# A change to a kernel

A Trainium2 kernel in raw Bass. Each change is traced through the code before it is run; then its result is given, and at the end why.

## The inputs

From the reference program:

~~~python
kernel_name = 'mk_xattn_ffn_d1_seqx_r8_828e6c'
~~~

The reference program's inputs, by name, type and shape:

~~~text
x: float32 [64, 128, 128]
ctx_768: float32 [64, 77, 96]
L0_xattn_q_w: float32 [128, 128]
L0_xattn_q_b: float32 [128]
L0_xattn_kv_w: float32 [96, 256]
L0_xattn_kv_b: float32 [256]
L0_xattn_proj_w: float32 [128, 128]
L0_xattn_proj_b: float32 [128]
L0_ffn_gamma: float32 [128]
L0_ffn_beta: float32 [128]
L0_ffn_router_w: float32 [8, 128]
L0_ffn_W1: float32 [8, 128, 512]
L0_ffn_W2: float32 [8, 512, 128]
~~~

## The kernel

This version passes the check below. Parts that the changes do not touch are left out, as marked.

~~~python
from contextlib import ExitStack
import concourse.bass as bass
from concourse import mybir
F = mybir.dt.float32
R = mybir.dt.float32r
U32 = mybir.dt.uint32
ALU = mybir.AluOpType
ACT = mybir.ActivationFunctionType
AX = mybir.AxisListType
NB, S, D = 64, 128, 128
CS, CD = 77, 96
H, HD = 16, 8
E, FF = 8, 512
NC = NB // 4
TC = 4 * S
KC = 4 * CS
SCALE = float(HD) ** -0.5
EPS = 1e-5
TEMP = 1.5
class Queue:
    def __init__(self, sems):
        self.items, self.sems, self.seen = [], sems, {}
    def wait(self, name, value):
        if value > self.seen.get(name, 0):
            self.seen[name] = value
            self.items.append((name, value))
    def do(self, fn, sem=None, n=1):
        self.items.append((fn, sem, n))
        if sem is not None:
            self.sems.count[sem] = self.sems.count.get(sem, 0) + n
    def emit(self, eng):
        for it in self.items:
            if isinstance(it[0], str):
                eng.wait_ge(self.sems[it[0]], it[1])
            else:
                ins = it[0](eng)
                if it[1] is not None:
                    ins.then_inc(self.sems[it[1]], it[2])
class Sems:
    def __init__(self, nc, ctx):
        self.nc, self.ctx, self.count, self.made = nc, ctx, {}, {}
    def __getitem__(self, name):
        if name not in self.made:
            self.made[name] = self.ctx.enter_context(self.nc.semaphore("s_" + name))
        return self.made[name]
class Banks:
    def __init__(self, name, tiles):
        self.name, self.tiles, self.n = name, tiles, 0
    def take(self, q):
        k = self.n
        self.n += 1
        slot, use = k % len(self.tiles), k // len(self.tiles)
        q.wait(f"{self.name}{slot}", use)
        return self.tiles[slot], f"{self.name}{slot}"
class InOrder(Banks):
    def take(self, q):
        k = self.n
        self.n += 1
        q.wait(self.name, k - len(self.tiles) + 1)
        return self.tiles[k % len(self.tiles)], self.name
def xattn_moe(nc, x, ctx_in, qw, qb, kw, kb, vw, vb, pw, pb, gam, bet, rwT, W1, W2, ident, sel, one24, iota, out):
    st = ExitStack()
    with st:
        sems = Sems(nc, st)
        pe, act, dve, pool, sp = (Queue(sems) for _ in range(5))
        def sbt(ctx, name, shape, dt=F):
            return ctx.enter_context(nc.sbuf_tensor(name, shape, dt))
        xres = nc.dram_tensor("xres", (NC, 128, 512), F, kind="Internal").ap()
        wsc = nc.dram_tensor("wsc", (NC, 32, 128), F, kind="Internal").ap()
        xnT = sbt(st, "xnT", [128, NC * TC])
        idf = sbt(st, "idf", [128, 128])
        sa = ExitStack()
        nm_ = [0]
        def A(shape, dt=F, n=1):
            nm_[0] += 1
            ts = [sbt(sa, f"a{nm_[0]}_{i}", shape, dt) for i in range(n)]
            return ts[0] if n == 1 else ts
        selr = A([128, 16, 128], R)
        qwh, qwl, rwh, rwl = (A([128, 128], R) for _ in range(4))
        kwh, kwl = (A([CD, 128], R) for _ in range(2))
        vwf = A([CD, 128])
        pwf = A([128, 128])
        vbb = A([CS, 128])
        pbb = A([128, 128])
        cols = A([128, 8])
        iot = A([128, 4, 8])
        nhalf = A([128, 4])
        xin = A([128, 4, 128], F, 4)
        cin = A([CS, 4, CD], F, 3)
        xh = A([128, 4, 128], F, 2)
        xTh = A([128, TC], R)
        xTl = A([128, TC], R)
        cf = A([CD, KC], F, 2)
        ch, cl = A([CD, KC], R), A([CD, KC], R)
        qf = A([128, TC])
        qh, ql = A([128, TC], R), A([128, TC], R)
        kf = A([128, KC])
        kh, kl = A([128, KC], R), A([128, KC], R)
        qc = A([128, 4, 4, S], R, 2)
        kc = A([128, 4, 4, CS], R, 2)
# ... lines 101 to 103 left out
        P = A([CS, 4 * S], F, 4)
# ... lines 105 to 107 left out
        rd = A([128, 16], F, 2)
        on = A([128, 128], F, 2)
        oT = A([128, 128], F, 2)
        x1 = A([128, 4, 128], F, 3)
        hh = A([128, 4, 128], F, 2)
        zz = A([128, 4, 128], F, 2)
        xr = A([128, 4, 128], F, 2)
        stg, wst = zz, hh[0]
        bst = A([128, 3, 4, 6])
        mv = A([128, 3, 4, 2], F, 2)
        rs = A([128, 3, 4], F, 2)
        ve = A([128, 3, 4], F, 2)
        ng = A([128, 3, 4], F, 2)
        zh, zl = A([128, TC], R), A([128, TC], R)
        lg = A([8, TC])
        sm = A([128, 4, 4, 8], F, 2)
        s4 = A([128, 3, 4], F, 2)
        m8 = A([128, 4, 8], F, 2)
        i8 = A([128, 4, 8], U32, 2)
        if8 = A([128, 4, 8], F, 2)
        wd = A([128, 4, 8], F, 2)
        wts = A([32, 128], F, 2)
        pa = ExitStack()
        def pt(ctx, name, n):
            return [ctx.enter_context(nc.psum_tensor(f"{name}{i}", [128, 512], F)) for i in range(n)]
        misc, bS, bT = Banks("misc", pt(pa, "pm", 3)), Banks("bS", pt(pa, "ps", 2)), Banks("bT", pt(pa, "pt", 2))
        bO = Banks("bO", pt(pa, "po", 1))
        def load(dst, src, sem):
            sp.do(lambda e: e.dma_start(dst, src), sem, 16)
        load(idf[:, :], ident, "ld_id")
        for t, (dst, src) in enumerate(((wst[:, 0, :], qw), (wst[0:CD, 1, :], kw), (wst[:, 2, 0:8], rwT), (vwf[:, :], vw),
                                        (pwf[:, :], pw), (vbb[:, :], vb), (pbb[:, :], pb), (cols[:, 0:1], qb),
                                        (cols[:, 1:2], kb), (cols[:, 2:3], gam), (cols[:, 3:4], bet),
                                        (cols[:, 4:5], one24), (iot[:, :, :], iota))):
            load(dst, src, "ld_w")
        n_ldw = sems.count["ld_w"]
        dve.do(lambda e: e.memset(bO.tiles[0][:, :], 0.0), "c_o")
        dve.do(lambda e: e.memset(nhalf[:, :], -0.5), "c_nh")
        for i in range(2):
# ... lines 147 to 153 left out
        dve.do(lambda e: e.memset(rwl[:, :].bitcast(F), 0.0), "c_rw")
        dve.wait("ld_w", n_ldw)
        dve.wait("c_rw", 2)
        dve.do(lambda e: e.tensor_scalar(cols[:, 0:1], cols[:, 0:1], SCALE, None, ALU.mult), "c_qb")
        for hi, src, k in ((qwh[:, :], wst[:, 0, :], "qw"), (kwh[:, :], wst[0:CD, 1, :], "kw"), (rwh[:, 0:8], wst[:, 2, 0:8], "rw")):
            dve.do(lambda e, hi=hi, src=src: e.tensor_copy(hi, src), "c_hi")
        dve.wait("c_hi", 3)
        for hi, lo, src in ((qwh[:, :], qwl[:, :], wst[:, 0, :]), (kwh[:, :], kwl[:, :], wst[0:CD, 1, :]),
                            (rwh[:, 0:8], rwl[:, 0:8], wst[:, 2, 0:8])):
            dve.do(lambda e, hi=hi, lo=lo, src=src: e.tensor_tensor(lo, src, hi.bitcast(F), ALU.subtract), "c_lo")
        for g in range(4):
            if g >= 2:
                sp.wait("c_sel", g - 1)
            load(stg[g % 2][:, :, :], sel[:, 4 * g:4 * g + 4, :], f"ld_sel{g % 2}")
            act.wait(f"ld_sel{g % 2}", 16 * (g // 2 + 1))
            act.do(lambda e, g=g: e.copy(selr[:, 4 * g:4 * g + 4, :], stg[g % 2][:, :, :]), "c_sel")
        done = {}
        def LX(c):
            if c >= 4:
                sp.wait(*done[("x1", 4 * (c - 4) + 3)])
            load(xin[c % 4][:, :, :], x[4 * c:4 * c + 4].rearrange("b n d -> n b d"), f"lx{c % 4}")
            if c >= 3:
                sp.wait("cT", c - 2)
            load(cin[c % 3][:, :, :], ctx_in[4 * c:4 * c + 4].rearrange("b m d -> m b d"), f"lc{c % 3}")
        def norm_stats(c, k, src):
            b = c % 2
            def stats(*i4):
                if c >= 1:
                    dve.wait(f"mv{k}", 4 * c)
                for i in i4:
                    dve.do(lambda e, i=i: e.bn_stats(bst[:, k, i, :], src[:, i, :]), f"bst{k}")
            def aggr():
                dve.wait(f"bst{k}", 4 * c + 4)
                if c >= 2:
                    dve.wait(f"rs{k}", c - 1)
                    dve.wait(f"nm_{k}", c - 1)
                for i in range(4):
                    dve.do(lambda e, i=i: e.bn_aggr(mv[b][:, k, i, :], bst[:, k, i, :]), f"mv{k}")
                pool.wait("c_nh", 1)
                pool.wait(f"mv{k}", 4 * c + 4)
                pool.do(lambda e: e.tensor_scalar(ve[b][:, k, :], mv[b][:, k, :, 1], EPS, None, ALU.add), f"ve{k}")
                pool.do(lambda e: e.tensor_scalar(ng[b][:, k, :], mv[b][:, k, :, 0], -1.0, None, ALU.mult), f"nm_{k}")
                pool.wait(f"ve{k}", c + 1)
                pool.do(lambda e: e.tensor_tensor(rs[b][:, k, :], ve[b][:, k, :], nhalf[:, :], ALU.pow), f"rs{k}")
            return [lambda: stats(0, 1), lambda: stats(2, 3), aggr]
        def norm_apply(c, k, dst, src, sem):
            b = c % 2
            pool.wait(f"rs{k}", c + 1)
            for i in range(4):
                pool.do(lambda e, i=i: e.tensor_scalar(dst[:, i, :], src[:, i, :], ng[b][:, k, i:i + 1], rs[b][:, k, i:i + 1],
                                                       ALU.add, ALU.mult), sem)
        def XH(c):
            if c >= 2:
                pool.wait("xT", c - 1)
            pool.wait(f"lx{c % 4}", 16 * (c // 4 + 1))
            norm_apply(c, 0, xh[c % 2], xin[c % 4], "xh")
        def XP(c):
            pool.wait("ld_w", n_ldw)
            pool.wait("xh", 4 * c + 4)
            for i in range(4):
                pool.do(lambda e, i=i: e.tensor_tensor(xin[c % 4][:, i, :], xin[c % 4][:, i, :], pbb[:, :], ALU.add), "xp")
        def LN1(c):
            steps = norm_stats(c, 0, xin[c % 4])
            return [lambda: dve.wait(f"lx{c % 4}", 16 * (c // 4 + 1)) or steps[0]()] + steps[1:]
        def XH(c):
            if c >= 2:
                dve.wait("xT", c - 1)
            norm_apply(c, 0, xh[c % 2], xin[c % 4], "xh")
        def XP(c):
            pool.wait("ld_w", n_ldw)
            pool.wait("xh", 4 * c + 4)
            for i in range(4):
                pool.do(lambda e, i=i: e.tensor_tensor(xin[c % 4][:, i, :], xin[c % 4][:, i, :], pbb[:, :], ALU.add), "xp")
        def XT(c):
            pe.wait("ld_id", 16)
            pe.wait("xh", 4 * c + 4)
            t, s = misc.take(pe)
            for i in range(4):
                pe.do(lambda e, i=i: e.transpose(t[:, i * 128:(i + 1) * 128], xh[c % 2][:, i, :], idf[:, :]),
                      "xT" if i == 3 else None)
            act.wait("xT", c + 1)
            act.wait("q", c)
            act.do(lambda e: e.copy(xTh[:, :], t[:, :]), "xTh")
            dve.wait("xTh", c + 1)
            dve.do(lambda e: e.tensor_tensor(xTl[:, :], t[:, :], xTh[:, :].bitcast(F), ALU.subtract), s)
            done[("xTl", c)] = (s, sems.count[s])
        def three(pe, out, w, xs, sem):
            (wh, wl), (xh_, xl) = w, xs
            pe.do(lambda e: e.matmul(out, wl, xh_, start=True, stop=False))
            pe.do(lambda e: e.matmul(out, wh, xh_, start=False, stop=False))
            pe.do(lambda e: e.matmul(out, wh, xl, start=False, stop=True), sem)
        def QP(c):
            pe.wait("c_lo", 3)
            pe.wait(*done[("xTl", c)])
            t, s = misc.take(pe)
            three(pe, t[:, :], (qwh[:, :], qwl[:, :]), (xTh[:, :], xTl[:, :]), "q")
# ... lines 250 to 253 left out
            done[("qf", c)] = (s, sems.count[s])
        def QH(c):
            dve.wait(*done[("qf", c)])
            dve.wait("qc", 4 * c)
            dve.do(lambda e: e.tensor_copy(qh[:, :], qf[:, :]), "qh")
        def QL(c):
            dve.wait("qh", c + 1)
            dve.do(lambda e: e.tensor_tensor(ql[:, :], qf[:, :], qh[:, :].bitcast(F), ALU.subtract), "ql")
        def CT(c):
            pe.wait(f"lc{c % 3}", 16 * (c // 3 + 1))
            t, s = misc.take(pe)
            for i in range(4):
                pe.do(lambda e, i=i: e.transpose(t[0:CD, i * CS:(i + 1) * CS], cin[c % 3][:, i, :], idf[0:CS, 0:CS]),
                      "cT" if i == 3 else None)
            act.wait("cT", c + 1)
            if c >= 2:
                act.wait("v", c - 1)
            act.do(lambda e: e.copy(cf[c % 2][:, :], t[0:CD, 0:KC]), s)
            done[("cf", c)] = (s, sems.count[s])
# ... lines 273 to 276 left out
        def CL(c):
            dve.wait("ch", c + 1)
            dve.do(lambda e: e.tensor_tensor(cl[:, :], cf[c % 2][:, :], ch[:, :].bitcast(F), ALU.subtract), "cl")
# ... lines 280 to 287 left out
        def KH(c):
            dve.wait(*done[("kf", c)])
            dve.wait("kc", 4 * c)
            dve.do(lambda e: e.tensor_copy(kh[:, :], kf[:, :]), "kh")
        def KL(c):
            dve.wait("kh", c + 1)
            dve.do(lambda e: e.tensor_tensor(kl[:, :], kf[:, :], kh[:, :].bitcast(F), ALU.subtract), "kl")
        def QC(c, g):
# ... lines 296 to 300 left out
            q = act if g % 2 else dve
            q.wait("qc", 4 * c + g + 1)
            if c >= 2:
                q.wait("S", 16 * (c - 1))
# ... lines 305 to 311 left out
            done[("qc", c, g)] = (s, sems.count[s])
        def KCOMB(c, g):
# ... lines 314 to 317 left out
            pe.do(lambda e: e.matmul(t[:, 0:KC], selr[:, 12 + g, :], kl[:, :], start=False, stop=True), "kc")
            act.wait("kc", 4 * c + g + 1)
            if c >= 2:
                act.wait("T", 16 * (c - 1))
# ... lines 322 to 324 left out
                                          bias=cols[:, 4:5]), s)
            done[("kc", c, g)] = (s, sems.count[s])
        def VP(c):
            pe.wait("ld_w", n_ldw)
            t, s = misc.take(pe)
            for i in range(4):
                pe.do(lambda e, i=i: e.matmul(t[0:CS, i * 128:(i + 1) * 128], cf[c % 2][:, i * CS:(i + 1) * CS], vwf[:, :],
                                              start=True, stop=True), "v" if i == 3 else None)
            dve.wait("v", c + 1)
            dve.wait("c_v9", 2)
            if c >= 2:
                dve.wait("Og", 16 * (c - 1))
            for i in range(4):
                dve.do(lambda e, i=i: e.tensor_tensor(v9[c % 2][:, i * H:(i + 1) * H, 0:8],
                                                      t[0:CS, i * 128:(i + 1) * 128].rearrange("p (h d) -> p h d", h=H),
                                                      vbb[:, :].rearrange("p (h d) -> p h d", h=H), ALU.add),
                       s if i == 3 else "v9")
            done[("v", c)] = (s, sems.count[s])
        def KD(p):
            c, i, s = p // 2, 2 * (p % 2), p % 2
            for g in range(4):
                sp.wait(*done[("kc", c, g)])
            sp.wait("c_kd", 2)
            if p >= 2:
                sp.wait("S", 8 * (p - 1))
            for j in range(4):
                load(kd[s][32 * j:32 * j + 32, :, :, j, :].rearrange("p i g m -> p (i g) m").bitcast(F),
                     kc[c % 2][32 * j:32 * j + 32, i:i + 2, :, :].rearrange("p i g m -> p (i g) m").bitcast(F), f"kd{s}")
        def QD(p):
            c, i, s = p // 2, 2 * (p % 2), p % 2
            for g in range(4):
                sp.wait(*done[("qc", c, g)])
            sp.wait("c_qd", 2)
            if p >= 2:
                sp.wait("T", 8 * (p - 1))
            for j in range(4):
                load(qd[s][32 * j:32 * j + 32, :, :, j, :].rearrange("p i g m -> p (i g) m").bitcast(F),
                     qc[c % 2][32 * j:32 * j + 32, i:i + 2, :, :].rearrange("p i g m -> p (i g) m").bitcast(F), f"qd{s}")
        def SC(b, g):
            c, i, p = b // 4, b % 4, b // 2
            pe.wait(*done[("qc", c, g)])
            pe.wait(f"kd{p % 2}", 64 * (p // 2 + 1))
            t, f = bS.take(pe)
# ... lines 368 to 432 left out
            done[("on", b)] = (f, sems.count[f])
# ... lines 434 to 452 left out
            done[("x1", b)] = (f, sems.count[f])
        def N2(c):
            steps = norm_stats(c, 1, x1[c % 3])
            def first():
                for b in range(4 * c, 4 * c + 4):
                    dve.wait(*done[("x1", b)])
                steps[0]()
            def apply():
                pool.wait("c_lo", 3)
                if c >= 2:
                    pool.wait("xr", 4 * (c - 1))
                    pool.wait("bst2", 4 * (c - 1))
                norm_apply(c, 1, hh[c % 2], x1[c % 3], "hh")
            return [first] + steps[1:] + [None] * 5 + [apply]
        def XR(c):
            pool.wait("hh", 4 * c + 4)
            if c >= 2:
                pool.wait(f"sx{c % 2}", 16 * (c // 2))
            for i in range(4):
                pool.do(lambda e, i=i: e.tensor_tensor(xr[c % 2][:, i, :], x1[c % 3][:, i, :], hh[c % 2][:, i, :], ALU.add), "xr")
            sp.wait("xr", 4 * c + 4)
            load(xres[c], xr[c % 2][:, :, :].rearrange("p a b -> p (a b)"), f"sx{c % 2}")
        def N3(c):
            steps = norm_stats(c, 2, hh[c % 2])
            def apply():
                pool.wait("c_sel", 4)
                if c >= 2:
                    pool.wait("zT", c - 1)
                norm_apply(c, 2, zz[c % 2], hh[c % 2], "zz")
            return [lambda: dve.wait("hh", 4 * c + 4) or steps[0]()] + steps[1:] + [None] * 5 + [apply]
        def ZT(c):
            pe.wait("zz", 4 * c + 4)
            t, f = misc.take(pe)
            for i in range(4):
                pe.do(lambda e, i=i: e.transpose(t[:, i * 128:(i + 1) * 128], zz[c % 2][:, i, :], idf[:, :]),
                      "zT" if i == 3 else None)
            act.wait("zT", c + 1)
            act.do(lambda e: e.activation(xnT[:, c * TC:(c + 1) * TC], t[:, :], ACT.Identity, bias=cols[:, 3:4],
                                          scale=cols[:, 2:3]), f)
            done[("xn", c)] = (f, sems.count[f])
        def ZH(c):
            dve.wait(*done[("xn", c)])
            dve.wait("rt", c)
            dve.do(lambda e: e.tensor_copy(zh[:, :], xnT[:, c * TC:(c + 1) * TC]), "zh")
        def ZL(c):
            dve.wait("zh", c + 1)
            dve.do(lambda e: e.tensor_tensor(zl[:, :], xnT[:, c * TC:(c + 1) * TC], zh[:, :].bitcast(F), ALU.subtract), "zl")
        def RT(c):
            pe.wait("zl", c + 1)
            t, f = misc.take(pe)
            three(pe, t[:, :], (rwh[:, :], rwl[:, :]), (zh[:, :], zl[:, :]), "rt")
# ... lines 504 to 506 left out
            done[("lg", c)] = (f, sems.count[f])
        def LT(c):
            b = c % 2
            pe.wait(*done[("lg", c)])
            t, f = misc.take(pe)
            for i in range(4):
                pe.do(lambda e, i=i: e.transpose(t[:, i * 8:(i + 1) * 8], lg[:, i * 128:(i + 1) * 128], idf[0:8, 0:8]),
                      "lT" if i == 3 else None)
            v = t[:, 0:32].rearrange("p (i e) -> p i e", e=8)
            dve.wait("lT", c + 1)
            dve.do(lambda e: e.tensor_reduce(s4[b][:, 0, :], v, AX.X, ALU.max), "r1")
            done[("lgt", c)] = (v, f)
        def LS(c):
            b = c % 2
            v, f = done[("lgt", c)]
            dve.wait("r1", c + 1)
            dve.do(lambda e: e.tensor_tensor(sm[b][:, 0, :, :], v, s4[b][:, 0, :].unsqueeze(2).to_broadcast([128, 4, 8]),
                                             ALU.subtract), f)
            act.wait(f, sems.count[f])
            act.do(lambda e: e.activation(sm[b][:, 1, :, :], sm[b][:, 0, :, :], ACT.Exp, scale=1.0 / TEMP), "r2")
        def TOP(c):
            b = c % 2
            s_, r_ = sm[b], s4[b]
            def total():
                dve.wait("r2", c + 1)
                dve.do(lambda e: e.tensor_reduce(r_[:, 1, :], s_[:, 1, :, :], AX.X, ALU.add), "r3")
            def inverse():
                dve.wait("r3", c + 1)
                dve.do(lambda e: e.reciprocal(r_[:, 2, :], r_[:, 1, :]), "r4")
            def probs():
                dve.wait("r4", c + 1)
                dve.do(lambda e: e.tensor_tensor(s_[:, 2, :, :], s_[:, 1, :, :],
                                                 r_[:, 2, :].unsqueeze(2).to_broadcast([128, 4, 8]), ALU.mult), "r5")
            def sort(*i4):
                dve.wait("r5", c + 1)
                for i in i4:
                    dve.do(lambda e, i=i: e.max(m8[b][:, i, :], s_[:, 2, i, :]), "r6")
            def index(*i4):
                dve.wait("r6", 4 * c + 4)
                for i in i4:
                    dve.do(lambda e, i=i: e.max_index(i8[b][:, i, :], m8[b][:, i, :], s_[:, 2, i, :]), "r7")
            def floats():
                dve.wait("r7", 4 * c + 4)
                dve.do(lambda e: e.tensor_copy(if8[b][:, :, :], i8[b][:, :, :]), "r8")
            def equal():
                dve.wait("r8", c + 1)
                for k in range(2):
                    dve.do(lambda e, k=k: e.tensor_tensor(s_[:, 3 * k, :, :], iot[:, :, :],
                                                          if8[b][:, :, k].unsqueeze(2).to_broadcast([128, 4, 8]),
                                                          ALU.is_equal), "r9")
            def either():
                dve.wait("r9", 2 * c + 2)
                dve.do(lambda e: e.tensor_tensor(s_[:, 0, :, :], s_[:, 0, :, :], s_[:, 3, :, :], ALU.add), "r10")
            def weights():
                dve.wait("r10", c + 1)
                if c >= 2:
                    dve.wait("wT", c - 1)
                dve.do(lambda e: e.tensor_tensor(wd[b][:, :, :], s_[:, 0, :, :], s_[:, 2, :, :], ALU.mult), "wd")
            return [total, inverse, probs, lambda: sort(0, 1), lambda: sort(2, 3), lambda: index(0, 1), lambda: index(2, 3), floats, equal, either, weights]
        def WT(c):
            b = c % 2
            pe.wait("wd", c + 1)
            t, f = misc.take(pe)
            pe.do(lambda e: e.transpose(t[0:32, 0:128], wd[b][:, :, :].rearrange("p a b -> p (a b)"), idf[:, :]), "wT")
            act.wait("wT", c + 1)
            if c >= 2:
                act.wait(f"sw{b}", 16 * (c // 2))
            act.do(lambda e: e.copy(wts[b][:, :], t[0:32, 0:128]), f)
            sp.wait(f, sems.count[f])
            load(wsc[c], wts[b][:, :], f"sw{b}")
        def at(c, *fns):
            return [lambda fn=fn: fn(c) for fn in fns] if 0 <= c < NC else []
        def front(c0, i):
            c, n = c0 + 1, c0 + 2
            if i == 0:
                return at(c, CT, XH, CH, CL, XT, XP)
            if i == 1:
                return at(c, KP, QP, KH) + at(n, LX) + at(c, KL, QH, QL) + [None]
            two = lambda *gs: [(lambda g=g: KCOMB(c, g)) if k == "k" else (lambda g=g: QC(c, g)) for k, g in gs] if 0 <= c < NC else []
            if i == 2:
                return two(("k", 0), ("k", 1), ("k", 2), ("k", 3), ("q", 0), ("q", 1))
            return two(("q", 2), ("q", 3)) + at(c, VP) + (LN1(n) if 0 <= n < NC else [])
        def after(c):
            gap = lambda n: [None] * n
            return (N2(c) + gap(7) + N3(c) + at(c, XR) + gap(8) + at(c, ZT) + gap(3) + at(c, ZH, ZL) + gap(3) + at(c, RT)
                    + gap(4) + [lambda: LT(c) or LS(c)] + gap(3) + TOP(c) + gap(2) + at(c, WT))
        tail = []
        ok = lambda b: 0 <= b < NB
        for t in range(-8, NB + 15):
            c0, i = divmod(t, 4)
            if i == 1 and 0 <= c0 - 2 < NC:
                tail += after(c0 - 2)
            near = front(c0, i)
            steps = []
            if t % 2 == 1 and ok(t + 1):
                KD((t + 1) // 2)
# ... lines 603 to 636 left out
            for f_ in near[fed:]:
                if f_:
                    f_()
        for f_ in tail:
            if f_:
                f_()
        endA = {k: v for k, v in sems.count.items() if v}
        sa.close()
        pa.close()
        sb_, pb_ = ExitStack(), ExitStack()
        nb = [0]
        def Bt(shape, dt=F, n=1):
            nb[0] += 1
            ts = [sbt(sb_, f"b{nb[0]}_{i}", shape, dt) for i in range(n)]
            return ts[0] if n == 1 else ts
        w1h, w1l, w2h, w2l = (Bt([128, E, 512], R) for _ in range(4))
        wraw = Bt([128, 2, 512], F, 2)
        gh, gl = Bt([128, TC], R, 2), Bt([128, TC], R, 2)
        sf, sh, sl = Bt([128, TC], F, 3), Bt([128, TC], R, 6), Bt([128, TC], R, 6)
        wb = Bt([128, TC], F, 4)
        ty = Bt([128, TC], F, 2)
        acc = Bt([128, TC], F, 2)
        xo = Bt([128, TC], F, 2)
        oo = Bt([128, TC], F, 2)
        bH, bY, bF = Banks("bH", pt(pb_, "qh", 4)), InOrder("yw", pt(pb_, "qy", 2)), InOrder("oo", pt(pb_, "qf", 1))
        for q in (pe, act, dve, sp):
            for k, v in endA.items():
                q.wait(k, v)
        W2v = W2.rearrange("e (k p) d -> e p k d", p=128)
        def WL(e_):
            s = e_ % 2
            if e_ >= 2:
                sp.wait("wlo", 2 * (e_ - 1))
            load(wraw[s][:, 0, :], W1[e_], f"wr{s}")
            load(wraw[s][:, 1, :].rearrange("p (k d) -> p k d", k=4), W2v[e_], f"wr{s}")
        def WS(e_):
            s = e_ % 2
            dve.wait(f"wr{s}", 32 * (e_ // 2 + 1))
            for hi, k in ((w1h, 0), (w2h, 1)):
                dve.do(lambda e, hi=hi, k=k: e.tensor_copy(hi[:, e_, :], wraw[s][:, k, :]), "whi")
            dve.wait("whi", 2 * e_ + 2)
            for hi, lo, k in ((w1h, w1l, 0), (w2h, w2l, 1)):
                dve.do(lambda e, hi=hi, lo=lo, k=k: e.tensor_tensor(lo[:, e_, :], wraw[s][:, k, :], hi[:, e_, :].bitcast(F),
                                                                  ALU.subtract), "wlo")
        def GP(c):
            s = c % 2
            if c >= 2:
                dve.wait("M1", 32 * (c - 1))
            dve.do(lambda e: e.tensor_copy(gh[s][:, :], xnT[:, c * TC:(c + 1) * TC]), "gh")
            dve.wait("gh", c + 1)
            dve.do(lambda e: e.tensor_tensor(gl[s][:, :], xnT[:, c * TC:(c + 1) * TC], gh[s][:, :].bitcast(F), ALU.subtract), "gl")
        def WB(u):
            c, e_, s = u // E, u % E, u % 4
            if u >= 4:
                sp.wait("yw", u - 3)
            src = wsc[c].rearrange("(t e) n -> e t n", t=4)[e_].partition_broadcast(128)
            load(wb[s][:, :].rearrange("p (t n) -> p t n", t=4), src, f"wb{s}")
        def M1(u, f):
            c, e_, k = u // E, u % E, 4 * u + f
            pe.wait("wlo", 2 * min(u + 1, E))
            pe.wait("gl", c + 1)
            t, s = bH.take(pe)
            fs = slice(f * 128, (f + 1) * 128)
            three(pe, t[:, :], (w1h[:, e_, fs], w1l[:, e_, fs]), (gh[c % 2][:, :], gl[c % 2][:, :]), "M1")
            act.wait("M1", k + 1)
            if k >= 3:
                act.wait("sl", k - 2)
            act.do(lambda e: e.activation(sf[k % 3][:, :], t[:, :], ACT.Silu), "sf")
            if k >= 6:
                act.wait("M2", k - 5)
            act.do(lambda e: e.activation(sh[k % 6][:, :], t[:, :], ACT.Silu), s)
            dve.wait("sf", k + 1)
            dve.wait(s, sems.count[s])
            if k >= 6:
                dve.wait("M2", k - 5)
            dve.do(lambda e: e.tensor_tensor(sl[k % 6][:, :], sf[k % 3][:, :], sh[k % 6][:, :].bitcast(F), ALU.subtract), "sl")
        def M2(u, f):
            c, e_, k = u // E, u % E, 4 * u + f
            pe.wait("sl", k + 1)
            if f == 0:
                M2.t, _ = bY.take(pe)
            t = M2.t
            fs = slice(f * 128, (f + 1) * 128)
            pe.do(lambda e: e.matmul(t[:, :], w2l[:, e_, fs], sh[k % 6][:, :], start=(f == 0), stop=False))
            pe.do(lambda e: e.matmul(t[:, :], w2h[:, e_, fs], sh[k % 6][:, :], start=False, stop=False))
            pe.do(lambda e: e.matmul(t[:, :], w2h[:, e_, fs], sl[k % 6][:, :], start=False, stop=(f == 3)), "M2")
        def YW(u):
            c, e_, s = u // E, u % E, u % 4
            t = M2.t
            dve.wait("M2", 4 * u + 4)
            dve.wait(f"wb{s}", 16 * (u // 4 + 1))
            if e_ == 0:
                if c >= 2:
                    dve.wait("fT", c - 1)
                dve.do(lambda e: e.tensor_tensor(acc[c % 2][:, :], t[:, :], wb[s][:, :], ALU.mult), "yw")
            else:
                dve.do(lambda e: e.tensor_tensor(ty[u % 2][:, :], t[:, :], wb[s][:, :], ALU.mult), "yw")
            dve.wait("yw", u + 1)
            if e_:
                if e_ > 1:
                    dve.wait("ac", c * 7 + e_ - 1)
                dve.do(lambda e: e.tensor_tensor(acc[c % 2][:, :], acc[c % 2][:, :], ty[u % 2][:, :], ALU.add), "ac")
        def XO(c):
            s = c % 2
            if c >= 2:
                sp.wait("oo", c - 1)
            load(xo[s][:, :], xres[c], f"xo{s}")
        def FIN(c):
            s = c % 2
            pe.wait("ac", 7 * c + 7)
            t, f = bF.take(pe)
            for i in range(4):
                pe.do(lambda e, i=i: e.transpose(t[:, i * 128:(i + 1) * 128], acc[s][:, i * 128:(i + 1) * 128], idf[:, :]),
                      "fT" if i == 3 else None)
            dve.wait("fT", c + 1)
            dve.wait(f"xo{s}", 16 * (c // 2 + 1))
            if c >= 2:
                dve.wait(f"so{s}", 16 * (c // 2))
            dve.do(lambda e: e.tensor_tensor(oo[s][:, :], t[:, :], xo[s][:, :], ALU.add), "oo")
            sp.wait("oo", c + 1)
            load(out[4 * c:4 * c + 4].rearrange("b n d -> n b d"), oo[s][:, :].rearrange("p (b d) -> p b d", b=4), f"so{s}")
        WL(0)
        WL(1)
        WB(0)
        WB(1)
        GP(0)
        NU = NC * E
        LAG = 3
        for k in range(4 * NU + LAG + 1):
            u, f = divmod(k, 4)
            c, e_ = divmod(u, E)
            if u < NU:
                if f == 0:
                    if u < E:
                        WS(u)
                        if u + 2 < E:
                            WL(u + 2)
                    if u + 2 < NU:
                        WB(u + 2)
                    if e_ == 4:
                        XO(c)
                        if c + 1 < NC:
                            GP(c + 1)
                M1(u, f)
            k2 = k - LAG
            if 0 <= k2 < 4 * NU:
                u2, f2 = divmod(k2, 4)
                M2(u2, f2)
                if f2 == 3:
                    YW(u2)
            if k >= 4 * E and (k - 4 * E) % (4 * E) == 6:
                FIN((k - 4 * E) // (4 * E))
        FIN(NC - 1)
        for s in range(2):
            sp.wait(f"so{s}", 16 * (NC // 2))
            sp.wait(f"sx{s}", 16 * (NC // 2))
            sp.wait(f"sw{s}", 16 * (NC // 2))
        block = st.enter_context(nc.Block())
        @block.sync
        def _(e):
            sp.emit(e)
        @block.tensor
        def _(e):
            pe.emit(e)
        @block.scalar
        def _(e):
            act.emit(e)
        @block.vector
        def _(e):
            dve.emit(e)
        @block.gpsimd
        def _(e):
            pool.emit(e)
        pb_.close()
        sb_.close()
def _selectors():
    import numpy as np
    sel = np.zeros((128, 16, 128), np.float32)
    for kind, parts in enumerate(((0, 2), (1,), (0, 1), (2,))):
        for g in range(4):
            for j in range(4):
                for d in range(HD):
                    for p in parts:
                        sel[(4 * g + j) * HD + d, 4 * kind + g, 32 * j + 8 * p + d] = 1.0
    return sel
def kernel(**inputs):
# ... lines 823 to 828 left out
    one24 = np.zeros((128, 1), np.float32)
    one24[24] = 1.0
    iota = np.broadcast_to(np.arange(8, dtype=np.float32), (128, 4, 8))
# ... lines 832 to 842 left out
    for name, a in args:
        a = np.ascontiguousarray(a)
        arrays[f"in_{name}"] = a
        aps.append(nc.dram_tensor(f"in_{name}", a.shape, mybir.dt.from_np(a.dtype), kind="ExternalInput").ap())
    o = nc.dram_tensor("out_0", (NB, S, D), F, kind="ExternalOutput").ap()
# ... lines 848 to 851 left out
~~~

## The check

Each version is built for the chip and then run in the instruction-level simulator with its race detector on. The run must end, and the outputs must be finite and agree with the reference within bounds. A version can fail by a data race, a semaphore race, a deadlock, NaN or inf, wrong values, a read of memory that it has not written, or a refusal by the build. The simulator fills memory that was never written with NaN and refuses most reads of bytes that still belong to an earlier tile.

## Change 1, to the kernel above

~~~diff
--- before.py
+++ after.py
@@ -46,11 +46,14 @@
 class Banks:
     def __init__(self, name, tiles):
         self.name, self.tiles, self.n = name, tiles, 0
+        self.turn, self.uses = list(range(len(tiles))), [0] * len(tiles)
+    def free(self, q, slot):
+        q.wait(f"{self.name}{slot}", self.uses[slot])
     def take(self, q):
-        k = self.n
+        slot = self.turn[self.n % len(self.turn)]
         self.n += 1
-        slot, use = k % len(self.tiles), k // len(self.tiles)
-        q.wait(f"{self.name}{slot}", use)
+        self.free(q, slot)
+        self.uses[slot] += 1
         return self.tiles[slot], f"{self.name}{slot}"
 class InOrder(Banks):
     def take(self, q):
@@ -75,21 +78,45 @@
             nm_[0] += 1
             ts = [sbt(sa, f"a{nm_[0]}_{i}", shape, dt) for i in range(n)]
             return ts[0] if n == 1 else ts
-        selr = A([128, 16, 128], R)
-        qwh, qwl, rwh, rwl = (A([128, 128], R) for _ in range(4))
+        def K(shape, dt=F, n=1):
+            nm_[0] += 1
+            ts = [sbt(st, f"k{nm_[0]}_{i}", shape, dt) for i in range(n)]
+            return ts[0] if n == 1 else ts
+        selr = K([128, 16, 128], R)
+        rwh, rwl = (K([128, 128], R) for _ in range(2))
+        cols = K([128, 8])
+        iot = K([128, 4, 8])
+        nhalf = K([128, 4])
+        xh = K([128, 4, 128], F, 2)
+        xTh = K([128, TC], R)
+        xTl = K([128, TC], R)
+        x1 = K([128, 4, 128], F, 3)
+        hh = K([128, 4, 128], F, 2)
+        zz = K([128, 4, 128], F, 2)
+        xr = K([128, 4, 128], F, 2)
+        bst = K([128, 3, 4, 6])
+        mv = K([128, 3, 4, 2], F, 2)
+        rs = K([128, 3, 4], F, 2)
+        ve = K([128, 3, 4], F, 2)
+        ng = K([128, 3, 4], F, 2)
+        zh, zl = K([128, TC], R), K([128, TC], R)
+        lg = K([8, TC])
+        sm = K([128, 4, 4, 8], F, 2)
+        s4 = K([128, 3, 4], F, 2)
+        m8 = K([128, 4, 8], F, 2)
+        i8 = K([128, 4, 8], U32, 2)
+        if8 = K([128, 4, 8], F, 2)
+        wd = K([128, 4, 8], F, 2)
+        wts = K([32, 128], F, 2)
+        stg, wst = zz, hh[0]
+        qwh, qwl = (A([128, 128], R) for _ in range(2))
         kwh, kwl = (A([CD, 128], R) for _ in range(2))
         vwf = A([CD, 128])
         pwf = A([128, 128])
         vbb = A([CS, 128])
         pbb = A([128, 128])
-        cols = A([128, 8])
-        iot = A([128, 4, 8])
-        nhalf = A([128, 4])
         xin = A([128, 4, 128], F, 4)
         cin = A([CS, 4, CD], F, 3)
-        xh = A([128, 4, 128], F, 2)
-        xTh = A([128, TC], R)
-        xTl = A([128, TC], R)
         cf = A([CD, KC], F, 2)
         ch, cl = A([CD, KC], R), A([CD, KC], R)
         qf = A([128, TC])
@@ -108,39 +135,28 @@
         rd = A([128, 16], F, 2)
         on = A([128, 128], F, 2)
         oT = A([128, 128], F, 2)
-        x1 = A([128, 4, 128], F, 3)
-        hh = A([128, 4, 128], F, 2)
-        zz = A([128, 4, 128], F, 2)
-        xr = A([128, 4, 128], F, 2)
-        stg, wst = zz, hh[0]
-        bst = A([128, 3, 4, 6])
-        mv = A([128, 3, 4, 2], F, 2)
-        rs = A([128, 3, 4], F, 2)
-        ve = A([128, 3, 4], F, 2)
-        ng = A([128, 3, 4], F, 2)
-        zh, zl = A([128, TC], R), A([128, TC], R)
-        lg = A([8, TC])
-        sm = A([128, 4, 4, 8], F, 2)
-        s4 = A([128, 3, 4], F, 2)
-        m8 = A([128, 4, 8], F, 2)
-        i8 = A([128, 4, 8], U32, 2)
-        if8 = A([128, 4, 8], F, 2)
-        wd = A([128, 4, 8], F, 2)
-        wts = A([32, 128], F, 2)
-        pa = ExitStack()
         def pt(ctx, name, n):
             return [ctx.enter_context(nc.psum_tensor(f"{name}{i}", [128, 512], F)) for i in range(n)]
-        misc, bS, bT = Banks("misc", pt(pa, "pm", 3)), Banks("bS", pt(pa, "ps", 2)), Banks("bT", pt(pa, "pt", 2))
-        bO = Banks("bO", pt(pa, "po", 1))
+        misc, bS, bT = Banks("misc", pt(st, "pm", 3)), Banks("bS", pt(st, "ps", 2)), Banks("bT", pt(st, "pt", 2))
+        bO = Banks("bO", pt(st, "po", 1))
         def load(dst, src, sem):
             sp.do(lambda e: e.dma_start(dst, src), sem, 16)
+        def x_load(c):
+            load(xin[c % 4][:, :, :], x[4 * c:4 * c + 4].rearrange("b n d -> n b d"), f"lx{c % 4}")
+        def c_load(c):
+            load(cin[c % 3][:, :, :], ctx_in[4 * c:4 * c + 4].rearrange("b m d -> m b d"), f"lc{c % 3}")
+        x_load(0)
         load(idf[:, :], ident, "ld_id")
-        for t, (dst, src) in enumerate(((wst[:, 0, :], qw), (wst[0:CD, 1, :], kw), (wst[:, 2, 0:8], rwT), (vwf[:, :], vw),
-                                        (pwf[:, :], pw), (vbb[:, :], vb), (pbb[:, :], pb), (cols[:, 0:1], qb),
-                                        (cols[:, 1:2], kb), (cols[:, 2:3], gam), (cols[:, 3:4], bet),
-                                        (cols[:, 4:5], one24), (iot[:, :, :], iota))):
+        c_load(0)
+        for dst, src in ((wst[:, 0, :], qw), (wst[0:CD, 1, :], kw), (wst[:, 2, 0:8], rwT), (cols[:, 0:1], qb),
+                         (cols[:, 1:2], kb), (cols[:, 4:5], one24)):
             load(dst, src, "ld_w")
-        n_ldw = sems.count["ld_w"]
+        for g in range(2):
+            load(stg[g][:, :, :], sel[:, 4 * g:4 * g + 4, :], f"ld_sel{g}")
+        for dst, src in ((vwf[:, :], vw), (pwf[:, :], pw), (vbb[:, :], vb), (pbb[:, :], pb), (cols[:, 2:3], gam),
+                         (cols[:, 3:4], bet), (iot[:, :, :], iota)):
+            load(dst, src, "ld_v")
+        n_ldw, n_ldv = sems.count["ld_w"], sems.count["ld_v"]
         dve.do(lambda e: e.memset(bO.tiles[0][:, :], 0.0), "c_o")
         dve.do(lambda e: e.memset(nhalf[:, :], -0.5), "c_nh")
         for i in range(2):
@@ -164,17 +180,19 @@
         for g in range(4):
             if g >= 2:
                 sp.wait("c_sel", g - 1)
-            load(stg[g % 2][:, :, :], sel[:, 4 * g:4 * g + 4, :], f"ld_sel{g % 2}")
+                load(stg[g % 2][:, :, :], sel[:, 4 * g:4 * g + 4, :], f"ld_sel{g % 2}")
             act.wait(f"ld_sel{g % 2}", 16 * (g // 2 + 1))
             act.do(lambda e, g=g: e.copy(selr[:, 4 * g:4 * g + 4, :], stg[g % 2][:, :, :]), "c_sel")
         done = {}
         def LX(c):
             if c >= 4:
                 sp.wait(*done[("x1", 4 * (c - 4) + 3)])
-            load(xin[c % 4][:, :, :], x[4 * c:4 * c + 4].rearrange("b n d -> n b d"), f"lx{c % 4}")
+            if c >= 1:
+                x_load(c)
             if c >= 3:
                 sp.wait("cT", c - 2)
-            load(cin[c % 3][:, :, :], ctx_in[4 * c:4 * c + 4].rearrange("b m d -> m b d"), f"lc{c % 3}")
+            if c >= 1:
+                c_load(c)
         def norm_stats(c, k, src):
             b = c % 2
             def stats(*i4):
@@ -202,16 +220,6 @@
             for i in range(4):
                 pool.do(lambda e, i=i: e.tensor_scalar(dst[:, i, :], src[:, i, :], ng[b][:, k, i:i + 1], rs[b][:, k, i:i + 1],
                                                        ALU.add, ALU.mult), sem)
-        def XH(c):
-            if c >= 2:
-                pool.wait("xT", c - 1)
-            pool.wait(f"lx{c % 4}", 16 * (c // 4 + 1))
-            norm_apply(c, 0, xh[c % 2], xin[c % 4], "xh")
-        def XP(c):
-            pool.wait("ld_w", n_ldw)
-            pool.wait("xh", 4 * c + 4)
-            for i in range(4):
-                pool.do(lambda e, i=i: e.tensor_tensor(xin[c % 4][:, i, :], xin[c % 4][:, i, :], pbb[:, :], ALU.add), "xp")
         def LN1(c):
             steps = norm_stats(c, 0, xin[c % 4])
             return [lambda: dve.wait(f"lx{c % 4}", 16 * (c // 4 + 1)) or steps[0]()] + steps[1:]
@@ -220,7 +228,7 @@
                 dve.wait("xT", c - 1)
             norm_apply(c, 0, xh[c % 2], xin[c % 4], "xh")
         def XP(c):
-            pool.wait("ld_w", n_ldw)
+            pool.wait("ld_v", n_ldv)
             pool.wait("xh", 4 * c + 4)
             for i in range(4):
                 pool.do(lambda e, i=i: e.tensor_tensor(xin[c % 4][:, i, :], xin[c % 4][:, i, :], pbb[:, :], ALU.add), "xp")
@@ -260,6 +268,7 @@
             dve.wait("qh", c + 1)
             dve.do(lambda e: e.tensor_tensor(ql[:, :], qf[:, :], qh[:, :].bitcast(F), ALU.subtract), "ql")
         def CT(c):
+            pe.wait("ld_id", 16)
             pe.wait(f"lc{c % 3}", 16 * (c // 3 + 1))
             t, s = misc.take(pe)
             for i in range(4):
@@ -325,12 +334,13 @@
                                           bias=cols[:, 4:5]), s)
             done[("kc", c, g)] = (s, sems.count[s])
         def VP(c):
-            pe.wait("ld_w", n_ldw)
+            pe.wait("ld_v", n_ldv)
             t, s = misc.take(pe)
             for i in range(4):
                 pe.do(lambda e, i=i: e.matmul(t[0:CS, i * 128:(i + 1) * 128], cf[c % 2][:, i * CS:(i + 1) * CS], vwf[:, :],
                                               start=True, stop=True), "v" if i == 3 else None)
             dve.wait("v", c + 1)
+            dve.wait("ld_v", n_ldv)
             dve.wait("c_v9", 2)
             if c >= 2:
                 dve.wait("Og", 16 * (c - 1))
@@ -487,6 +497,7 @@
                 pe.do(lambda e, i=i: e.transpose(t[:, i * 128:(i + 1) * 128], zz[c % 2][:, i, :], idf[:, :]),
                       "zT" if i == 3 else None)
             act.wait("zT", c + 1)
+            act.wait("ld_v", n_ldv)
             act.do(lambda e: e.activation(xnT[:, c * TC:(c + 1) * TC], t[:, :], ACT.Identity, bias=cols[:, 3:4],
                                           scale=cols[:, 2:3]), f)
             done[("xn", c)] = (f, sems.count[f])
@@ -590,12 +601,47 @@
             gap = lambda n: [None] * n
             return (N2(c) + gap(7) + N3(c) + at(c, XR) + gap(8) + at(c, ZT) + gap(3) + at(c, ZH, ZL) + gap(3) + at(c, RT)
                     + gap(4) + [lambda: LT(c) or LS(c)] + gap(3) + TOP(c) + gap(2) + at(c, WT))
+        wraw = [xh]
+        W2v = W2.rearrange("e (k p) d -> e p k d", p=128)
+        def WL(e_):
+            s = e_ % 2
+            if e_ >= 2:
+                sp.wait("wlo", 2 * (e_ - 1))
+            if e_ == 0:
+                sp.wait("xT", NC)
+            load(flat(wraw[s][0]), W1[e_], f"wr{s}")
+            load(flat(wraw[s][1]).rearrange("p (k d) -> p k d", k=4), W2v[e_], f"wr{s}")
+        def flat(t):
+            return t[:, :, :].rearrange("p a b -> p (a b)") if len(t.shape) == 3 else t[:, :]
+        def WS(e_, w):
+            s = e_ % 2
+            pool.wait(f"wr{s}", 32 * (e_ // 2 + 1))
+            for k in range(2):
+                pool.do(lambda e, k=k: e.tensor_copy(w(2 * k, e_), flat(wraw[s][k])), "whi")
+            pool.wait("whi", 2 * e_ + 2)
+            for k in range(2):
+                pool.do(lambda e, k=k: e.tensor_tensor(w(2 * k + 1, e_), flat(wraw[s][k]), w(2 * k, e_).bitcast(F),
+                                                       ALU.subtract), "wlo")
+        def GP(c, hi, lo):
+            dve.wait(*done[("xn", c)])
+            dve.do(lambda e: e.tensor_copy(hi[:, :], xnT[:, c * TC:(c + 1) * TC]), "gh")
+            dve.wait("gh", c + 1)
+            dve.do(lambda e: e.tensor_tensor(lo[:, :], xnT[:, c * TC:(c + 1) * TC], hi[:, :].bitcast(F), ALU.subtract), "gl")
+        def first_load():
+            WL(0)
+            pool.wait("qc", 4 * NC)
+            pool.wait("kc", 4 * NC)
+            WS(0, lambda kind, e_: selr[:, 4 * kind:4 * kind + 4, :].rearrange("p a b -> p (a b)"))
+            dve.wait("q", NC)
+            GP(0, xTh, xTl)
         tail = []
         ok = lambda b: 0 <= b < NB
-        for t in range(-8, NB + 15):
+        for t in range(-8, NB + 4):
             c0, i = divmod(t, 4)
             if i == 1 and 0 <= c0 - 2 < NC:
                 tail += after(c0 - 2)
+            if t == NB - 2:
+                first_load()
             near = front(c0, i)
             steps = []
             if t % 2 == 1 and ok(t + 1):
@@ -637,67 +683,54 @@
             for f_ in near[fed:]:
                 if f_:
                     f_()
-        for f_ in tail:
-            if f_:
-                f_()
+        tail += after(NC - 1)
+        misc.turn = [2]
         endA = {k: v for k, v in sems.count.items() if v}
         sa.close()
-        pa.close()
-        sb_, pb_ = ExitStack(), ExitStack()
+        sb_ = ExitStack()
         nb = [0]
         def Bt(shape, dt=F, n=1):
             nb[0] += 1
             ts = [sbt(sb_, f"b{nb[0]}_{i}", shape, dt) for i in range(n)]
             return ts[0] if n == 1 else ts
-        w1h, w1l, w2h, w2l = (Bt([128, E, 512], R) for _ in range(4))
-        wraw = Bt([128, 2, 512], F, 2)
-        gh, gl = Bt([128, TC], R, 2), Bt([128, TC], R, 2)
+        wx = Bt([128, E - 1, 4, 512], R)
+        wraw.append([Bt([128, 512]), Bt([128, 512])])
+        gh, gl = [xTh, Bt([128, TC], R)], [xTl, Bt([128, TC], R)]
         sf, sh, sl = Bt([128, TC], F, 3), Bt([128, TC], R, 6), Bt([128, TC], R, 6)
         wb = Bt([128, TC], F, 4)
         ty = Bt([128, TC], F, 2)
         acc = Bt([128, TC], F, 2)
         xo = Bt([128, TC], F, 2)
         oo = Bt([128, TC], F, 2)
-        bH, bY, bF = Banks("bH", pt(pb_, "qh", 4)), InOrder("yw", pt(pb_, "qy", 2)), InOrder("oo", pt(pb_, "qf", 1))
-        for q in (pe, act, dve, sp):
+        bH = Banks("bH", bS.tiles + bT.tiles)
+        bY, bF = InOrder("yw", [misc.tiles[0], bO.tiles[0]]), InOrder("oo", [misc.tiles[1]])
+        for q in (act, dve, pool, sp):
             for k, v in endA.items():
                 q.wait(k, v)
-        W2v = W2.rearrange("e (k p) d -> e p k d", p=128)
-        def WL(e_):
-            s = e_ % 2
-            if e_ >= 2:
-                sp.wait("wlo", 2 * (e_ - 1))
-            load(wraw[s][:, 0, :], W1[e_], f"wr{s}")
-            load(wraw[s][:, 1, :].rearrange("p (k d) -> p k d", k=4), W2v[e_], f"wr{s}")
-        def WS(e_):
-            s = e_ % 2
-            dve.wait(f"wr{s}", 32 * (e_ // 2 + 1))
-            for hi, k in ((w1h, 0), (w2h, 1)):
-                dve.do(lambda e, hi=hi, k=k: e.tensor_copy(hi[:, e_, :], wraw[s][:, k, :]), "whi")
-            dve.wait("whi", 2 * e_ + 2)
-            for hi, lo, k in ((w1h, w1l, 0), (w2h, w2l, 1)):
-                dve.do(lambda e, hi=hi, lo=lo, k=k: e.tensor_tensor(lo[:, e_, :], wraw[s][:, k, :], hi[:, e_, :].bitcast(F),
-                                                                  ALU.subtract), "wlo")
-        def GP(c):
-            s = c % 2
-            if c >= 2:
-                dve.wait("M1", 32 * (c - 1))
-            dve.do(lambda e: e.tensor_copy(gh[s][:, :], xnT[:, c * TC:(c + 1) * TC]), "gh")
-            dve.wait("gh", c + 1)
-            dve.do(lambda e: e.tensor_tensor(gl[s][:, :], xnT[:, c * TC:(c + 1) * TC], gh[s][:, :].bitcast(F), ALU.subtract), "gl")
+        for b_ in (bS, bT):
+            for s_ in range(2):
+                b_.free(pe, s_)
+        def W(kind, e_):
+            if e_ == 0:
+                return selr[:, 4 * kind:4 * kind + 4, :].rearrange("p a b -> p (a b)")
+            return wx[:, e_ - 1, kind, :]
         def WB(u):
-            c, e_, s = u // E, u % E, u % 4
+            (c, e_), s = units[u], u % 4
             if u >= 4:
                 sp.wait("yw", u - 3)
+            sp.wait(f"sw{c % 2}", 16 * (c // 2 + 1))
             src = wsc[c].rearrange("(t e) n -> e t n", t=4)[e_].partition_broadcast(128)
             load(wb[s][:, :].rearrange("p (t n) -> p t n", t=4), src, f"wb{s}")
+        units = [(c, e_) for e_ in range(E) for c in range(2)] + [(c, e_) for c in range(2, NC) for e_ in range(E)]
+        last = {c: units.index((c, E - 1)) for c in range(NC)}
+        accs = {}
         def M1(u, f):
-            c, e_, k = u // E, u % E, 4 * u + f
-            pe.wait("wlo", 2 * min(u + 1, E))
+            (c, e_), k = units[u], 4 * u + f
+            pe.wait("wlo", 2 * e_ + 2)
             pe.wait("gl", c + 1)
             t, s = bH.take(pe)
             fs = slice(f * 128, (f + 1) * 128)
-            three(pe, t[:, :], (w1h[:, e_, fs], w1l[:, e_, fs]), (gh[c % 2][:, :], gl[c % 2][:, :]), "M1")
+            three(pe, t[:, :], (W(0, e_)[:, fs], W(1, e_)[:, fs]), (gh[c % 2][:, :], gl[c % 2][:, :]), "M1")
             act.wait("M1", k + 1)
             if k >= 3:
                 act.wait("sl", k - 2)
@@ -711,17 +744,21 @@
                 dve.wait("M2", k - 5)
             dve.do(lambda e: e.tensor_tensor(sl[k % 6][:, :], sf[k % 3][:, :], sh[k % 6][:, :].bitcast(F), ALU.subtract), "sl")
         def M2(u, f):
-            c, e_, k = u // E, u % E, 4 * u + f
+            (c, e_), k = units[u], 4 * u + f
             pe.wait("sl", k + 1)
+            if k == 0:
+                misc.free(pe, 0)
+                misc.free(pe, 1)
+                bO.free(pe, 0)
             if f == 0:
                 M2.t, _ = bY.take(pe)
             t = M2.t
             fs = slice(f * 128, (f + 1) * 128)
-            pe.do(lambda e: e.matmul(t[:, :], w2l[:, e_, fs], sh[k % 6][:, :], start=(f == 0), stop=False))
-            pe.do(lambda e: e.matmul(t[:, :], w2h[:, e_, fs], sh[k % 6][:, :], start=False, stop=False))
-            pe.do(lambda e: e.matmul(t[:, :], w2h[:, e_, fs], sl[k % 6][:, :], start=False, stop=(f == 3)), "M2")
+            pe.do(lambda e: e.matmul(t[:, :], W(3, e_)[:, fs], sh[k % 6][:, :], start=(f == 0), stop=False))
+            pe.do(lambda e: e.matmul(t[:, :], W(2, e_)[:, fs], sh[k % 6][:, :], start=False, stop=False))
+            pe.do(lambda e: e.matmul(t[:, :], W(2, e_)[:, fs], sl[k % 6][:, :], start=False, stop=(f == 3)), "M2")
         def YW(u):
-            c, e_, s = u // E, u % E, u % 4
+            (c, e_), s = units[u], u % 4
             t = M2.t
             dve.wait("M2", 4 * u + 4)
             dve.wait(f"wb{s}", 16 * (u // 4 + 1))
@@ -734,16 +771,18 @@
             dve.wait("yw", u + 1)
             if e_:
                 if e_ > 1:
-                    dve.wait("ac", c * 7 + e_ - 1)
+                    dve.wait("ac", accs[c])
                 dve.do(lambda e: e.tensor_tensor(acc[c % 2][:, :], acc[c % 2][:, :], ty[u % 2][:, :], ALU.add), "ac")
+                accs[c] = sems.count["ac"]
         def XO(c):
             s = c % 2
             if c >= 2:
                 sp.wait("oo", c - 1)
+            sp.wait(f"sx{s}", 16 * (c // 2 + 1))
             load(xo[s][:, :], xres[c], f"xo{s}")
         def FIN(c):
             s = c % 2
-            pe.wait("ac", 7 * c + 7)
+            pe.wait("ac", accs[c])
             t, f = bF.take(pe)
             for i in range(4):
                 pe.do(lambda e, i=i: e.transpose(t[:, i * 128:(i + 1) * 128], acc[s][:, i * 128:(i + 1) * 128], idf[:, :]),
@@ -755,37 +794,43 @@
             dve.do(lambda e: e.tensor_tensor(oo[s][:, :], t[:, :], xo[s][:, :], ALU.add), "oo")
             sp.wait("oo", c + 1)
             load(out[4 * c:4 * c + 4].rearrange("b n d -> n b d"), oo[s][:, :].rearrange("p (b d) -> p b d", b=4), f"so{s}")
-        WL(0)
         WL(1)
         WB(0)
         WB(1)
-        GP(0)
+        GP(1, gh[1], gl[1])
+        WS(1, W)
         NU = NC * E
         LAG = 3
         for k in range(4 * NU + LAG + 1):
             u, f = divmod(k, 4)
-            c, e_ = divmod(u, E)
             if u < NU:
+                c, e_ = units[u]
                 if f == 0:
-                    if u < E:
-                        WS(u)
-                        if u + 2 < E:
-                            WL(u + 2)
+                    if u % 2 == 0 and u < 2 * E - 4:
+                        WL(u // 2 + 2)
+                        WS(u // 2 + 2, W)
                     if u + 2 < NU:
                         WB(u + 2)
                     if e_ == 4:
                         XO(c)
-                        if c + 1 < NC:
-                            GP(c + 1)
                 M1(u, f)
+                n = c + 1
+                if c >= 1 and n < NC and ((n > 2 and f == 3 and e_ == 3) or (n == 2 and f == 0 and e_ == E - 1)):
+                    dve.wait("M1", 4 * last[n - 2] + 4)
+                    GP(n, gh[n % 2], gl[n % 2])
             k2 = k - LAG
             if 0 <= k2 < 4 * NU:
                 u2, f2 = divmod(k2, 4)
                 M2(u2, f2)
                 if f2 == 3:
                     YW(u2)
-            if k >= 4 * E and (k - 4 * E) % (4 * E) == 6:
-                FIN((k - 4 * E) // (4 * E))
+            for c in range(NC):
+                if k == 4 * last[c] + 10:
+                    FIN(c)
+            for _ in range(2):
+                f_ = tail.pop(0) if tail else None
+                if f_:
+                    f_()
         FIN(NC - 1)
         for s in range(2):
             sp.wait(f"so{s}", 16 * (NC // 2))
@@ -807,7 +852,6 @@
         @block.gpsimd
         def _(e):
             pool.emit(e)
-        pb_.close()
         sb_.close()
 def _selectors():
     import numpy as np
~~~

### Trace

1. Hunks in order.
- `Banks`: gains `turn`, `uses`, `free`; `take` picks `turn[n % len(turn)]`.
- Allocation: `selr`, `xh`, `xTh`, `xTl`, `x1`, `hh`, `zz`, `xr`, the norm and router tiles move to `K` (stack `st`); PSUM tiles move to `st`.
- Loads: `x_load(0)`, `c_load(0)` go ahead of the `ld_w` loads; `ld_w` splits into `ld_w` (6 loads, 96) and `ld_v` (7 loads, 112); `sel` groups 0 and 1 load early; `LX(0)` skips its loads.
- The shadowed `XH`, `XP` go. `XP`, `VP`, `ZT` wait on `ld_v`; `CT` waits on `ld_id`.
- `WL`, `WS` (now on pool), `GP`, `first_load` at t = 62; `wraw[0]` is `xh`, expert 0 lands in `selr`, `gh[0]`/`gl[0]` are `xTh`/`xTl`.
- The loop ends at t = 67; `after(15)` and the leftover `tail` run inside phase B; `misc.turn = [2]`.
- Phase B: `wx`, `bH` on the `bS`/`bT` banks, `bY` on `misc.tiles[0]` and `bO`, `bF` on `misc.tiles[1]`; pe no longer waits on `endA`, pool does.
- `units`, `last`, `accs`, new `sw`/`sx` waits, new `GP` and `FIN` timing.

2. `Banks.take` waits for `uses[slot]`, which equals `k // len` while `turn` is whole. After `turn = [2]` the slot is always 2 and the count continues. Equivalent.

3. SBUF, bytes per partition. Persistent: `xnT` 32768, `idf` 512, `selr` 8192, `rwh`/`rwl` 1024, `xh` 4096, `xTh`/`xTl` 4096, `x1` 6144, `hh`/`zz`/`xr` 12288, `zh`/`zl` 4096, `lg` 2048, `sm` 1024, `wts` 1024, `m8`/`i8`/`if8`/`wd` 1024, small tiles about 1150: about 79500. Phase B: `wx` 57344, `wraw` 4096, `gh`/`gl` 4096, `sf`/`sh`/`sl` 30720, `wb` 8192, four pairs 16384: 120832. Total about 200300, which is 195.6 KiB against about 208 KiB. It fits. Phase A holds the same tiles as before. PSUM stays at 8 banks.

4. Readers of `ld_v` data. `vwf`, `vbb`, `pbb`, `cols[:, 2:4]` have direct waits. `iot` is read on dve in `equal`, after `dve.wait("ld_v", n_ldv)` in `VP(0)` on the same queue. `pwf` is read in left-out lines on pe; `VP(0)` at t = -1 puts `pe.wait("ld_v", n_ldv)` ahead of any batch step. The bias readers of `cols[:, 1:2]` and `cols[:, 4:5]` follow matmuls behind `c_lo`, which follows `ld_w`. Those waits are partly left out. `ld_sel0` counts 16 early and 32 at g = 2, matching `16 * (g // 2 + 1)`.

5. `first_load` at t = 62 (c0 = 15, i = 2). `XT(15)` was traced at t = 56, so `xT` reaches 16 and frees both `xh` tiles. `QC(15, 3)` was traced at t = 59 and `KCOMB(15, *)` at t = 58, so `qc` and `kc` reach 64; the printed `kc` increment sits on the last `selr` matmul, and matmuls complete in program order. `xTh`/`xTl` readers end at `q` = 16, which dve waits for. `done[("xn", 0)]` exists. Pool blocks on `wr0` >= 32; the loads sit on sp behind waits traced earlier, so no cycle forms.

6. Operand legality of `WS` on pool. `tensor_copy` and `tensor_tensor` write float32r in SBUF, with no PSUM operand. Whether GpSimd may write float32r, and whether it rounds as VectorE does, the Trainium skill does not say. If it does not round, `lo` is zero and `hi` holds the full value. This stays an open build risk. The read of `hi` is guarded by `pool.wait("whi", 2 * e_ + 2)`.

7. Does the shorter loop finish the batches? t runs to 67, four past batch 63; the stage offsets are left out. `after(c0 - 2)` is added at t = 4c + 9, so `after(14)` at t = 65 and `after(15)` after the loop. Its length is about 70 entries, plus the leftover, at two per k: done near k = 60, far ahead of chunk 14 (u = 112).

8. pe without `endA`. `M1(0,0)` waits on `wlo` 2, `gl` 1, and `free` of `bS`, `bT`. It reads `selr`, `xTh`, `xTl`, all persistent. `sf`, `sh`, `sl`, `wx`, `wb` are written by act, dve, pool and sp, which wait on `endA`. The `bH` semaphores are new names starting at 0, with one increment per take on the `sh` activation. `M2` at k = 0 frees `misc` 0, 1 and `bO` 0; the increment pattern on `bO0` is left out. A `LT` traced before the loop end has its `LS` in the same lambda, so `misc` counts are complete. `bF` uses `misc.tiles[1]`, first at k = 66, after that free.

9. Weights. `WL(2)` at u = 0 waits `wlo` 2 and overwrites `xh`; `WL(3)` at u = 2 waits `wlo` 4; `WL(7)` at u = 10 waits 12. `wr0` runs 32, 64, 96, 128. Each waiter takes the full 32 of two loads, and the next pair issues only after `wlo`. `M1` for expert e waits `2e + 2`; `WS(e)` is traced at u = 2e - 4, before u = 2e. Sound.

10. `GP` timing. `last[0]` = 14, `last[1]` = 15, `last[c]` = 8c + 7. `GP(2)` fires at unit (1,7), u = 15, f = 0, waiting `M1` >= 60, the end of u = 14. `GP(3)` at (2,3) waits 64. Order 0, 1, 2 and so on keeps `gh` = c + 1. `GP(15)` at (14,3) finds `done[("xn", 15)]` set by the tail.

11. `YW` and `ty`. With interleaving, u = 2 is (0,1), u = 3 is (1,1), u = 4 is (0,2). `ty[0]` is read by the add of u = 2 and rewritten by the multiply of u = 4. The wait `ac` >= `accs[0]` comes after that multiply. Between them dve waits `yw` for u = 3 and, for the add of u = 3, nothing on `ac` since e = 1.

12. Is that write after read ordered? In the old order, add(u - 1) waited `ac` for add(u - 2) whenever e > 1, so the multiply at u was covered. Old case: add of (c-1,7) at odd u - 1 reads `ty[1]`; (c,0) writes `acc`; (c,1) writes `ty[1]` with no `ac` wait between, since `FIN` came later. That gap of the same form exists in the passing code, but a closer look is due. The dve queue is strict FIFO. Between add(2) and multiply(4) dve issues `sl` operations for k = 15 to 22 and waits `yw` on multiply(3), issued after add(2). It also waits on `M2` 20, which pe reached after `sl` 20, a dve instruction issued after add(2). Completion of a later dve instruction is thus observed before the write; on a FIFO engine the earlier read has drained. Closed, with some doubt about the detector's same-engine rule.

13. `FIN`. `YW(14)` is at k = 62, `FIN(0)` at 66; `YW(15)` at 66, `FIN(1)` at 70. `YW(16)` at k = 70 waits `fT` >= 1, traced at 66. `YW(24)` waits 2. `FIN(15)` would need k = 518, beyond 515, so it runs once after the loop. `XO(0)` at u = 8, `XO(1)` at u = 9, `XO(2)` at u = 20 waits `oo` 1. `sx` and `sw` waits: at `XO(0)` `sx0` is already near 128; the `endA` waits cover early chunks, and for c = 14, 15 the wait is 128, the full count.

14. Tail against phase B on the PSUM side: only bank `misc` 2, serialized by `free`. Tail tiles are all on the stack `st`.

15. Weighing. No certain fault appears. The riskiest new access is pool overwriting `selr`, closed by `pool.wait("qc", 4 * NC)` and `pool.wait("kc", 4 * NC)`. Open risks are float32r output on GpSimd, the `ty` reuse and the left-out stage offsets. The forecast is a pass.

Verdict before the run: it passes the check (chance of passing: 62 in 100).

### Result

The version passed the check.

## Why change 1 passed

A near version failed with a data race:

~~~text
RaceCondition: Single-core race (core 0)
READ(idf) without proper synchronization with prior op WRITE(idf) that updates s_ld_id to 16, but this READ only waited on s_ld_id >= 0. The prior op is SDMA packets on HWDGE queue of SP (qSPDynamicHW) engines 0,1,2,3,4,5,6,7,8,9,10,11,12,13,14,15 (#1 on engine 0).
Prior Instruction I-53 :  SP DMACopy out=[dt.float32@idf_set:[[128, 128], [1, 128]]] in=[dt.float32@in_ident_set:[[128, 128], [1, 128]]] queue=qSPDynamicHW mode=Copy oob_is_err=True cce_op=AluOpType.bypass single_packet=False ant_dge_precooked=True  update:S[s_ld_id]+=16
[cut]
~~~

From that version to this one:

~~~diff
--- before.py
+++ after.py
@@ -269,4 +269,5 @@
             dve.do(lambda e: e.tensor_tensor(ql[:, :], qf[:, :], qh[:, :].bitcast(F), ALU.subtract), "ql")
         def CT(c):
+            pe.wait("ld_id", 16)
             pe.wait(f"lc{c % 3}", 16 * (c // 3 + 1))
             t, s = misc.take(pe)
~~~

The exposed place is the identity tile. `front` puts `CT` first for c = 0, so its transposes are the first printed readers of `idf`, ahead of the `pe.wait("ld_id", 16)` in `XT`. The change issues `c_load(0)` directly after `load(idf[:, :], ident, "ld_id")`, and `lc0` is the only other printed wait before that read.

The rule comes from the Trainium skill, "DMA: Bandwidth & Descriptors": completion is not FIFO per issuing engine, and an increment lands only after earlier writes of the same DMA engine. The message shows the `idf` load on all 16 engines. By the page's rule, the 77-partition `cin` load uses 11, so `lc0` = 16 says nothing about the other 5.

The added `pe.wait("ld_id", 16)` in `CT` closes this. Without it the message reports a read that "only waited on s_ld_id >= 0" against I-53. The reader is cut off and is likely the `CT` transpose.

The original `CT` had no such wait. There `LX(0)` was issued behind `sp.wait("c_sel", g - 1)`, which follows a 128-partition `sel` load issued after `idf`; that chain likely protected it. Behaviour on the chip: not run.

The trace in hindsight. The forecast was right, but the wait that the near version lacks was only listed in step 1 and never tested. Steps 5, 8, 9 and 10 carried the forecast, and their counts hold.

Step 12 is false in "since `FIN` came later". In the old code `FIN(c-1)` ran at k = 32c + 6, before the multiply of (c,1) at k = 32c + 10, so `ac` was covered through `fT`, and the gap that the step names in the passing code was not there. Its closing chain through `M2` 20 and `sl` 20 holds.

Step 3, "small tiles about 1150": they sum to 1040.

Steps 4, 7 and 8 rested on left-out lines. The pass settles float32r on pool, the `ty` reuse and the shorter loop for the build and the simulator only.

To carry over. When a change moves loads earlier or reorders them on one queue, find the first reader of each loaded tile and check that it waits on that load's own semaphore, directly or through a chain of waits, or on a later load of that queue that covers all its DMA engines. A wait on a later load from the same sync or scalar queue that is spread over fewer DMA engines does not cover it.
